# A change to a kernel

A Trainium2 kernel in Tile for eight cores. Each change is traced through the code before it is run; then its result is given, and at the end why.

## The inputs

From the reference program:

~~~python
kernel_name = 'mk_cond_seq_d2_seqx_r4_95e627'
~~~

The reference program's inputs, by name, type and shape, before any split over the cores:

~~~text
x: bfloat16 [4, 512, 288]
cond_1152: bfloat16 [4, 288]
L0_cond_w_adaln: bfloat16 [288, 1728]
L0_cond_b_adaln: bfloat16 [1728]
L0_cond_w_qkv: bfloat16 [288, 864]
L0_cond_b_qkv: bfloat16 [864]
L0_cond_w_proj: bfloat16 [288, 288]
L0_cond_b_proj: bfloat16 [288]
L0_cond_w_gate: bfloat16 [288, 4]
L0_cond_w1: bfloat16 [4, 288, 1152]
L0_cond_b1: bfloat16 [4, 1152]
L0_cond_w2: bfloat16 [4, 1152, 288]
L0_cond_b2: bfloat16 [4, 288]
L1_cond_P: bfloat16 [288, 64]
L1_cond_W: bfloat16 [2016, 288]
L1_cond_b: bfloat16 [2016]
~~~

## The kernel

This version passes the check below. Parts that the changes do not touch are left out, as marked.

~~~python
import concourse.bass as bass
import concourse.tile as tile
from concourse import mybir
F32 = mybir.dt.float32
BF = mybir.dt.bfloat16
U32 = mybir.dt.uint32
I32 = mybir.dt.int32
ALU = mybir.AluOpType
ACTF = mybir.ActivationFunctionType
AX = mybir.AxisListType
C = 288
NH = 16
HD = 18
NE = 4
HID = 1152
NCHOL = (6, 4)
NSIGN = (14, 6)
WARM1 = 60
TAIL0 = 5
NSQ = 4
BIAS = {'ln1': 3000.0, 'const': 2000.0, 'pv1': -4000.0, 'v': -1000.0, 'att0': -8000.0, 'post0': 4000.0, 'moe0': -7000.0, 'gates1': 6000.0, 'comb': -4000.0, 'qk0': 6000.0, 'post1': 16000.0, 'rot': 27000.0, 'qk1': 9000.0, 'moe1': -4000.0, 'pv0': -8000.0, 'skew': -1000.0, 'check': -2000.0, 'tail0': -5000.0, 'chain': 3000.0, 'basis': -4000.0, 'd_b': -7000.0, 'gates0': 1000.0, 'd_q': 1000.0, 'd_x': 12000.0, 'd_p': -15000.0, 'd_e': -24000.0, 'd_v': -17000.0, 'd_a': 2000.0, 'd_w': 6000.0}
class _Op:
    __slots__ = ("eng", "call", "kind", "cost", "deps", "succ", "prio", "done", "start", "idx", "cols", "dma", "mode", "weight", "nm", "banks", "grp")
class Planner:
    LAT = {"PE": 200.0, "DVE": 150.0, "ACT": 150.0, "POOL": 150.0, "SP": 100.0}
    ENG = {"PE": 0, "ACT": 1, "DVE": 2, "POOL": 3, "SP": 4}
    def __init__(self, nc):
        self.ops = []
        self.live = True
        self.filler = None
        self.grp = ""
        self.bias = {}
        self.acc = {}
        self.tags = {}
        self.known = {}
        self.real = {"PE": nc.tensor, "ACT": nc.scalar, "DVE": nc.vector, "POOL": nc.gpsimd, "SP": nc.sync}
    def proxy(self, eng):
        planner = self
        class Proxy:
            def __getattr__(self, m):
                fn = getattr(planner.real[eng], m)
                def call(*a, **kw):
                    if not planner.live:
                        return fn(*a, **kw)
                    planner.add(eng, fn, m, a, kw)
                return call
        return Proxy()
    @staticmethod
    def region(ap):
        t = ap.tensor
        pat = ap.ap
        if "DRAM" in str(ap.space).upper() or not isinstance(ap.offset, int):
            return (t.name, 0, 1 << 30, 0, 1 << 30)
        pstr = pat[0][0]
        if pstr == 0:
            return (t.name, 0, 1 << 30, 0, 1 << 30)
        p0, f0 = ap.offset // pstr, ap.offset % pstr
        hi = f0 + sum(s * (n - 1) for s, n in pat[1:] if s > 0) + 1
        return (t.name, p0, p0 + pat[0][1], f0, hi)
    def add(self, eng, fn, m, a, kw):
        op = _Op()
        op.eng, op.call, op.kind, op.idx = eng, (fn, a, kw), m, len(self.ops)
        op.deps, op.succ, op.done, op.start, op.prio = {}, [], None, None, 0.0
        op.grp = self.grp
        outs = [kw[k] for k in ("out", "accum_out") if k in kw and kw[k] is not None]
        rest = list(a)
        if "out" not in kw:
            outs.append(rest.pop(0))
        ins = [v for v in rest + [v for k, v in kw.items() if k not in ("out", "accum_out")] if hasattr(v, "tensor") and hasattr(v, "offset")]
        if "in_offset" in kw:
            ins.append(kw["in_offset"].ap)
        op.nm = getattr(outs[0].tensor, "source_name", None) or outs[0].tensor.name
        op.banks = {ap.tensor.name for ap in outs + ins if "PSUM" in str(ap.space).upper()}
# ... lines 74 to 78 left out
        for ap in outs:
            self.touch(op, ap, True)
        self.ops.append(op)
    def slot(self, op, ap):
        t = ap.tensor
        tag = getattr(t, "tag", None)
        if tag is None:
            return
        if t.name not in self.known:
            bufs = t.tag_meta.bufs or 1
            hist = self.tags.setdefault(tag, [])
            self.known[t.name] = [h[0] for h in self.acc.get(hist[-bufs], [])] if len(hist) >= bufs else []
            hist.append(t.name)
        for o in self.known[t.name]:
            self.dep(op, o, "war")
    def dep(self, op, o, kind):
        if o is op:
            return
        if o.dma:
            lat = 0.0
        elif o.eng == op.eng and (o.eng == "PE" or kind != "raw"):
            lat = 0.0
        elif o.eng == op.eng:
            lat = 120.0
        else:
            lat = self.LAT[o.eng]
        key = lat if not (lat == 0.0 and o.eng == op.eng and kind != "raw" and not o.dma) else -1.0
        if op.deps.get(o, -2.0) < key:
            op.deps[o] = key
    def touch(self, op, ap, write):
# ... lines 109 to 111 left out
        for o, w, r in hist:
            if not (write or w):
                continue
            same = psum and write and w and o.eng == "PE" and op.eng == "PE"
            if same or (r[1] < p1 and p0 < r[2] and r[3] < f1 and f0 < r[4]):
                self.dep(op, o, "raw" if (w and not write) else "war")
        if write:
            hist[:] = [h for h in hist if not (h[2][1] >= p0 and h[2][2] <= p1 and h[2][3] >= f0 and h[2][4] <= f1) or h[0].eng == "PE" or psum]
        hist.append((op, write, reg))
    def cost(self, op, outs, ins, kw, a):
        def n(ap):
            k = 1
            for s in ap.shape[1:]:
                k *= s
            return k
        N = max([n(outs[0])] + [n(i) for i in ins if op.eng != "PE"])
# ... lines 128 to 140 left out
        elif op.eng == "ACT":
            op.cost = 58.0 + N * 0.833
            if op.kind == "activation" and "Identity" in str(a[2]):
                op.cost = 58.0 + N * 1.0 if not hasattr(kw.get("scale"), "tensor") else 210.0 + N * 0.92
            if op.nm in ("td", "gd"):
                op.cost += 1283.0
        elif op.eng == "DVE":
            two = op.kind in ("scalar_tensor_tensor",)
            op.cost = 70.0 + N * ((1.25 if N > 256 else 1.5 if N > 64 else 1.95) if two else 1.04)
            if op.kind == "tensor_copy" and all("SB" in str(p.space).upper() for p in outs + ins) and N > 16:
                op.cost = 70.0 + N * (0.26 if "bfloat" in str(ins[0].dtype) and "bfloat" in str(outs[0].dtype) else 0.52)
            if op.kind == "tensor_copy" and not all("SB" in str(p.space).upper() for p in outs + ins) and "bfloat" in str(ins[0].dtype) and "bfloat" in str(outs[0].dtype):
                op.cost = 70.0 + N * 0.51
            if op.kind == "memset":
                op.cost = 8.0 + N * 1.04
            sb = all("SB" in str(p.space).upper() for p in outs + ins)
            if op.kind == "tensor_scalar" and not sb and N >= 128:
                op.cost = 120.0 + N * (0.65 if N > 256 and "bfloat" in str(ins[0].dtype) else 1.04)
            if op.kind == "tensor_scalar" and sb and "bfloat" in str(outs[0].dtype) and "bfloat" in str(ins[0].dtype):
                op.cost = 70.0 + N * 0.68
        else:
            op.cost = 60.0 + N * (0.83 if op.kind == "memset" else 1.0 if op.kind == "tensor_copy" else 2.15)
            if kw.get("op") is not None and "pow" in str(kw.get("op")):
                op.cost = 346.0 + 159.0 * min(N, 2) + 50.0 * max(N - 2, 0)
    def plan(self, warm_at=None, hold=110.0):
        ops = self.ops
        for op in ops:
            op.succ = []
        for op in ops:
            for d in op.deps:
                d.succ.append(op)
        for op in reversed(ops):
            c = op.cost if op.cost is not None else max(30.0, op.cols / 1.6)
            tail = 0.0
# ... lines 175 to 177 left out
            op.prio = tail + c
        for op in ops:
            op.prio += self.bias.get(op.grp, 0.0)
        wait = {op: len(op.deps) for op in ops}
        ready = {e: [] for e in self.ENG}
        for op in ops:
            if not wait[op]:
                ready[op.eng].append(op)
# ... lines 186 to 188 left out
        tick, counted, warm, seq, mode = 0, 0.0, False, [], None
        rdy = {}
        last = {}
        def ready_at(op):
            if op not in rdy:
                rdy[op] = max([max(0.0, l) + d.done for d, l in op.deps.items()] + [0.0])
            t = rdy[op]
            for b in op.banks:
                for e2, d in last.get(b, {}).items():
                    if e2 != op.eng:
                        t = max(t, d + self.LAT[e2])
            return t
        left = len(ops)
        while left:
            best = None
# ... lines 204 to 220 left out
            if cost is None:
                k = int(start // tick_len)
                if k != tick and self.filler is None:
                    warm = counted >= 3060 and k == tick + 1
                    tick, counted = k, 0.0
                if self.filler is not None:
                    f = free["PE"]
                    while True:
                        k2 = int(f // tick_len)
                        if k2 != tick:
                            warm = counted >= 3060 and k2 == tick + 1
                            tick, counted = k2, 0.0
                        c = 128.0 / (1.95 if warm else 1.2) + (0.0 if mode == (128, 128) else 70.0)
                        if f + c + 30.0 > start:
# ... lines 235 to 239 left out
                    if k != tick:
                        warm = counted >= 3060 and k == tick + 1
                        tick, counted = k, 0.0
                cost = max(27.0, op.cols / (1.95 if warm else 1.2))
# ... lines 244 to 264 left out
        seq.sort(key=lambda o: o.start)
        self.seq = seq
        return seq
    def forget(self):
        self.ops, self.acc, self.tags, self.known = [], {}, {}, {}
    def make_filler(self, start):
        op = _Op()
        op.eng, op.kind, op.nm, op.start, op.done, op.deps, op.prio, op.idx = "PE", "matmul", "fill", start, start + 66.0, {}, 0.0, -1
        op.call = self.filler
        return op
    def issue(self, seq):
        for op in seq:
            fn, a, kw = op.call
            fn(*a, **kw)
def input_shard_spec():
    return {
        "x": (("core_a", "core_b"), None, None),
        "cond_1152": (("core_a", "core_b"), None),
    }
def kernel(tc, ins, outs):
# ... lines 285 to 296 left out
    pl = Planner(nc)
    V, A, G, T, SY = (pl.proxy(e) for e in ("DVE", "ACT", "POOL", "PE", "SP"))
    from contextlib import ExitStack
    with ExitStack() as st:
# ... lines 301 to 308 left out
        qbank = psQ.tile([128, 512], F32, name="qbank")
        fbank = psQ.tile([128, 512], F32, name="fbank")
        dp = st.enter_context(tc.tile_pool(name="dram", bufs=1, space=bass.MemoryType.DRAM))
        def S_tile(shape, dt, name):
            return psS.tile(shape, dt, name=name, tag="S")
        def A_tile(shape, dt, name):
            return psA.tile(shape, dt, name=name, tag="A")
        _cache = {}
        def one(shape, dt=F32, name=None):
            if name not in _cache:
                _cache[name] = cp.tile(shape, dt, name=name)
            return _cache[name]
        def O_tile(shape, dt, name):
            return psO.tile(shape, dt, name=name, tag="O")
        def R_tile(n):
            if n == 128:
                return qbank[:, 384:512]
            return qbank[:, 288:352]
# ... lines 327 to 338 left out
        pl.grp = "d_x"
# ... lines 340 to 343 left out
        pl.grp = "d_a"
# ... lines 345 to 347 left out
        pl.grp = "d_q"
        SY.dma_start(out=wq_sb[:], in_=wq_src[:, :, 0:576])
        pl.grp = "d_v"
        SY.dma_start(out=wv_sb[:], in_=wq_src[:, :, 576:864])
        pl.grp = "d_w"
# ... lines 353 to 357 left out
        pl.grp = "d_b"
# ... lines 359 to 361 left out
        pl.grp = "d_p"
# ... lines 363 to 369 left out
        pl.grp = "d_e"
# ... lines 371 to 374 left out
        def load_experts(es):
            for e in es:
                SY.dma_start(out=w1_sb[0:96, e], in_=w1[e].rearrange("(c p) h -> p c h", p=96))
                SY.dma_start(out=w2_sb[:, e], in_=w2[e].rearrange("(t p) c -> p t c", p=128))
        SY.dma_start(out=w1_sb[96:97, :, 2, :], in_=b1[None, :, :])
        load_experts((0, 1))
        pl.grp = "const"
# ... lines 382 to 386 left out
        pl.live = False
# ... lines 388 to 390 left out
        pl.live = True
        pl.filler = (nc.tensor.matmul, (fbank[:, 0:128],), dict(lhsT=wrm[:], rhs=wrm[:], start=False, stop=False, skip_group_check=True))
# ... lines 393 to 404 left out
        for c in range(3):
            V.memset(wqk[c][:].rearrange("p k h d -> p (k h d)").bitcast(F32), 0.0)
        qm = one([128, 4, 2, 4, 128], BF, "qm")
        for g in range(4):
            (V if g < 2 else G).memset(qm[:, g].rearrange("p t j q -> p (t j q)").bitcast(F32), 0.0)
        va = one([128, 4, NH, HD + 1], BF, "va")
        V.memset(va[:, :, :, HD:HD + 1], 1.0)
        bpad = one([1, 2, NH, 32], BF, "bpad")
        V.memset(bpad[:].rearrange("p k h d -> p (k h d)").bitcast(F32), 0.0)
# ... lines 414 to 421 left out
        def padded(n, dt=F32):
            t = zf if dt == F32 else zb
            a = _used[dt]
            _used[dt] = a + n
            return t[:, a:a + n]
        def pair(n, dt=F32):
            return [padded(n, dt) for _ in range(2)]
        def ab(ap):
            return ap.rearrange("p (a b) -> p a b", a=2)
        GI, GB = padded(128), padded(128, BF)
# ... lines 432 to 434 left out
        QQ, QB = ab(padded(128)), ab(padded(128, BF))
        RRs = pair(256)
        nXp, nX3p = pair(128)
        td = one([1, 1], F32, "td")
        A.activation(td[:], onef[0:1, :], ACTF.Tanh)
        th = one([96, 3], F32, "th")
        A.activation(th[:], c_col[:], ACTF.Tanh, scale=0.5)
        t2 = one([96, 3], F32, "t2")
        def chain_setup():
            pl.grp = "chain"
            idf = one([64, 64], F32, "idf")
            G.memset(idf[:], 0.0)
            G.affine_select(out=idf[:], in_=idf[:], compare_op=ALU.not_equal, fill=1.0, base=0, pattern=[[-1, 64]], channel_multiplier=1)
            nmask = one([64, 2, 64], F32, "nmask")
            G.memset(nmask[:], 0.0)
            for i in range(2):
                G.affine_select(out=nmask[:, i, :], in_=nmask[:, i, :], compare_op=ALU.is_ge, fill=-1.0, base=0, pattern=[[-1, 64]], channel_multiplier=1)
            nmask2 = one([64, 2, 64], F32, "nmask2")
            G.tensor_scalar(out=nmask2[:], in0=nmask[:], scalar1=0.5, scalar2=None, op0=ALU.mult)
            g_ps = qbank[0:64, 0:64]
            for c in range(3):
                T.matmul(g_ps, lhsT=p_sb[:, c, :], rhs=p_sb[:, c, :], start=(c == 0), stop=(c == 2))
            V.tensor_copy(out=GI[0:64, 0:64], in_=g_ps)
            V.tensor_copy(out=GI[0:64, 64:128], in_=idf[:])
            pt_ps = qbank[0:64, 0:C // 2].bitcast(BF)
            for c in range(3):
                T.transpose(pt_ps[:, c * 96:(c + 1) * 96], p_sb[:, c, :], idb[0:96, 0:96])
            V.tensor_copy(out=GB[0:64, 0:64], in_=g_ps)
            V.tensor_copy(out=GB[0:64, 64:128], in_=idf[:])
            pT = one([64, C], F32, "pT")
            V.tensor_copy(out=pT[:], in_=pt_ps)
        chain_setup()
        pl.grp = "ln1"
        KS = (96, 96, 97)
        G.memset(wad_a[:, :, 576:608], 0.0)
        def wad_of(k, v, more=0):
            if more:
                return (wad_a if v < 2 else wad_b)[0:KS[k], k, (v % 2 if v < 2 else v - 2) * C:]
            return wad_a[0:KS[k], k, v * C:(v + 1) * C] if v < 2 else wad_b[0:KS[k], k, (v - 2) * C:(v - 1) * C]
        def mod_cols(ps, col, v):
            for cc in range(3):
                for k in range(3):
                    T.matmul(ps[:, col + cc:col + cc + 1], lhsT=wad_of(k, v, 1)[:, cc * 96:cc * 96 + 128],
                             rhs=scol[0:KS[k], k:k + 1], start=(k == 0), stop=(k == 2))
        def stats(src, mv, ve, rstd, t0, n):
            for t in range(t0, t0 + n):
                bs = wk.tile([128, 6], F32, name="bs", tag="bs")
                V.bn_stats(out=bs[:], in_=src[:, t, :])
                V.bn_aggr(out=mv[:, t, :], in_=bs[:])
            V.tensor_scalar(out=ve[:, t0:t0 + n], in0=mv[:, t0:t0 + n, 1], scalar1=1e-6, scalar2=None, op0=ALU.add)
            G.tensor_tensor(out=rstd[:, t0:t0 + n], in0=ve[:, t0:t0 + n], in1=mhalf[:, 0:n], op=ALU.pow)
        def normalize(src, xh, mv, rstd, t):
            V.tensor_scalar(out=xh[:, t, :], in0=src[:, t, :], scalar1=mv[:, t, 0:1], scalar2=rstd[:, t:t + 1], op0=ALU.subtract, op1=ALU.mult)
        def normalize_act(src, xh, mv, rstd, t0, n):
            nmr = one([128, n], F32, "nmr")
            V.scalar_tensor_tensor(out=nmr[:], in0=mv[:, t0:t0 + n, 0], scalar=-1.0, in1=rstd[:, t0:t0 + n], op0=ALU.mult, op1=ALU.mult)
            for t in range(t0, t0 + n):
                A.activation(xh[:, t, :], src[:, t, :], ACTF.Identity, scale=rstd[:, t:t + 1], bias=nmr[:, t - t0:t - t0 + 1])
        def modulate(dst, c, ps, m, act):
            if act:
                A.activation(dst[0:96, c, :], ps, ACTF.Identity, scale=m[:, 3 + c:4 + c], bias=m[:, c:c + 1])
            else:
                V.tensor_scalar(out=dst[0:96, c, :], in0=ps, scalar1=m[:, 3 + c:4 + c], scalar2=m[:, c:c + 1], op0=ALU.mult, op1=ALU.add)
        xh1 = one([128, 4, C], BF, "xh1")
        mv1 = one([128, 4, 2], F32, "mv1")
        ve1 = one([128, 4], F32, "ve1")
        rstd1 = one([128, 4], F32, "rstd1")
        m1 = one([96, 6], F32, "m1")
        bcol = one([128, 8], F32, "bcol")
        xmT = one([96, 3, 512], BF, "xmT")
        if True:
            stats(x_sb, mv1, ve1, rstd1, 0, 2)
            stats(x_sb, mv1, ve1, rstd1, 2, 2)
            V.scalar_tensor_tensor(out=t2[:], in0=th[:], scalar=1.0, in1=c_col[:], op0=ALU.add, op1=ALU.mult)
            V.tensor_scalar(out=scol[0:96, :], in0=t2[:], scalar1=0.5, scalar2=None, op0=ALU.mult)
            normalize(x_sb, xh1, mv1, rstd1, 0)
            normalize(x_sb, xh1, mv1, rstd1, 1)
            m1_ps = A_tile([128, 6], F32, "m1_ps")
            mod_cols(m1_ps, 0, 0)
            mod_cols(m1_ps, 3, 1)
            V.tensor_copy(out=bpad[:, :, :, 0:HD], in_=brow[:, 0:576].rearrange("p (k h d) -> p k h d", k=2, d=HD))
            normalize_act(x_sb, xh1, mv1, rstd1, 2, 2)
            V.tensor_tensor(out=m1[:], in0=m1_ps[0:96, :], in1=plus[:], op=ALU.add)
            tp = [(S_tile, S_tile, O_tile)[c]([96, 512], BF, "tp1") for c in range(3)]
            for t in range(4):
                for c in range(3):
                    T.transpose(tp[c][:, t * 128:(t + 1) * 128], xh1[:, t, c * 96:(c + 1) * 96], idb[:])
            bc_ps = A_tile([128, 8], F32, "bc_ps")
            for k in range(2):
                for g in range(4):
                    T.matmul(bc_ps[:, k * 4 + g:k * 4 + g + 1], lhsT=bpad[0:1, k, 4 * g:4 * g + 4, :].rearrange("p h d -> p (h d)"),
                             rhs=ones[0:1, 0:1], start=True, stop=True)
            V.tensor_copy(out=bcol[:], in_=bc_ps[:])
            for c in range(3):
                modulate(xmT, c, tp[c][:], m1, c == 1)
        for c in range(3):
            (G.tensor_copy, A.copy, V.tensor_copy)[c](wqk[c][:, :, :, 0:HD], wq_sb[:, c, 0:576].rearrange("p (k h d) -> p k h d", k=2, d=HD))
        kT = one([128, 4, 512], BF, "kT")
        qT = one([128, 4, 256], BF, "qT")
        def qk_proj(pr, k, n, dst):
            pl.grp = "qk%d" % pr
            if k == 1:
                ks = [(S_tile, O_tile)[b]([128, 512], F32, "ks")[:] for b in range(2)]
            else:
                kb = S_tile([128, 2, 256], F32, "ks")
                ks = [kb[:, b, :] for b in range(2)]
            for b in range(2):
                g = 2 * pr + b
                for c in range(3):
                    T.matmul(ks[b], lhsT=wqk[c][:, k, 4 * g:4 * g + 4, :].rearrange("p h d -> p (h d)"), rhs=xmT[:, c, 0:n], start=(c == 0), stop=(c == 2))
            for b in range(2):
                g = 2 * pr + b
                if b == 0 and k == 1 and pr == 1 or (k == 0 and pr == 0):
                    V.tensor_scalar(out=dst[:, g, :], in0=ks[b], scalar1=bcol[:, 4 * k + g:4 * k + g + 1], scalar2=None, op0=ALU.add)
                else:
                    A.activation(dst[:, g, :], ks[b], ACTF.Identity, bias=bcol[:, 4 * k + g:4 * k + g + 1])
            if k == 0:
                spread(pr)
        def spread(pr):
            for j in range(4):
                r = slice(32 * j, 32 * j + 32)
                (G if pr else V).tensor_copy(out=qm[r, 2 * pr:2 * pr + 2, :, j, :], in_=qT[r, 2 * pr:2 * pr + 2, :].rearrange("p g (t q) -> p g t q", t=2))
        qk_proj(0, 1, 512, kT)
        qk_proj(0, 0, 256, qT)
        pl.grp = "v"
        for t in range(4):
            vs = (A_tile if t % 2 else O_tile)([128, C], F32, "vs")
            for c in range(3):
                T.matmul(vs[:], lhsT=xmT[:, c, t * 128:(t + 1) * 128], rhs=wv_sb[:, c, :], start=(c == 0), stop=(c == 2))
            A.copy(va[:, t, :, 0:HD], vs[:].rearrange("p (h d) -> p h d", d=HD))
        qk_proj(1, 1, 512, kT)
        qk_proj(1, 0, 256, qT)
        SCALE = HD ** -0.5
        wpg = one([96, 3, C], BF, "wpg")
        bpg = one([128, C], F32, "bpg")
        res = one([128, 2, C], F32, "res")
        def true_max():
            mxs = one([128, 2, NH], F32, "mxs")
            with tc.For_i(0, 4, 1) as g:
                for t in range(2):
                    for j in range(4):
                        sq = S_tile([128, 512], F32, "sq")
                        T.matmul(sq[:], lhsT=qm[:, bass.ds(g, 1), t, j, :].rearrange("p a q -> p (a q)"), rhs=kT[:, bass.ds(g, 1), :].rearrange("p a q -> p (a q)"), start=True, stop=True)
                        V.tensor_reduce(out=mxs[:, t, bass.ds(g * 4 + j, 1)], in_=sq[:], axis=AX.X, op=ALU.max)
            nm = one([128, 2, NH], BF, "nm")
            V.tensor_scalar(out=nm[:], in0=mxs[:], scalar1=-1.0, scalar2=None, op0=ALU.mult)
            nmT = one([NH, 256], BF, "nmT")
            np_ = A_tile([NH, 256], BF, "nm_ps")
            for t in range(2):
                T.transpose(np_[:, t * 128:(t + 1) * 128], nm[:, t, :], idb[:])
            V.tensor_copy(out=nmT[:], in_=np_[:])
            for h in range(NH):
                p0 = 32 * (h % 4) + HD
                SY.dma_start(out=qm[p0:p0 + 1, h // 4, :, h % 4, :], in_=nmT[h:h + 1, :])
        x2 = [one([128, 1, C], F32, "x2_%d" % t) for t in range(2)]
        def att_robust():
            oph = zf[:, 128:736].rearrange("p (t h d) -> p t h d", t=2, d=HD + 1)
            with tc.For_i(0, 4, 1) as g:
                for t in range(2):
                    og = O_tile([128, 4, HD + 1], F32, "og")
                    for kp in range(2):
                        sp = S_tile([128, 2, 512], F32, "sp")
                        for k2 in range(2):
                            kc = 2 * kp + k2
                            T.matmul(sp[:, k2, :], lhsT=kT[:, bass.ds(g, 1), kc * 128:(kc + 1) * 128].rearrange("p a q -> p (a q)"),
                                     rhs=qm[:, bass.ds(g, 1), t].rearrange("p a j q -> p (a j q)"), start=True, stop=True)
                        pt = ptp.tile([128, 2, 512], BF, name="pt", tag="pt")
                        A.activation(pt[:], sp[:], ACTF.Exp, scale=SCALE)
                        for j in range(4):
                            for k2 in range(2):
                                T.matmul(og[:, j, :], lhsT=pt[:, k2, j * 128:j * 128 + 128], rhs=va[:, 2 * kp + k2, bass.ds(g * 4 + j, 1), :].rearrange("p a d -> p (a d)"),
                                         start=(kp == 0 and j == 0 and k2 == 0), stop=(kp == 1 and j == 3 and k2 == 1))
                    V.tensor_copy(out=oph[:, t, bass.ds(g * 4, 4), :], in_=og[:])
            for t in range(2):
                post(oph[:, t], t, True)
        def experts_robust(t, n):
            with tc.For_i(0, n, 1) as e:
                hT = hp.tile([128, 9, 128], BF, name="hT", tag="hT")
                for t0, m in ((0, 5), (5, 4)):
                    hs = S_tile([128, 2, 512], F32, "hs")
                    for i in range(m):
                        for c in range(3):
                            K = 97 if c == 2 else 96
                            T.matmul(hs[:, i // 4, (i % 4) * 128:(i % 4) * 128 + 128], lhsT=w1_sb[0:K, bass.ds(e, 1), c, (t0 + i) * 128:(t0 + i + 1) * 128].rearrange("p a q -> p (a q)"),
                                     rhs=xnT[t][0:K, c, :], start=(c == 0), stop=(c == 2))
                    A.activation(hT[:, t0:t0 + m, :].rearrange("p n q -> p (n q)"), hs[:].rearrange("p a q -> p (a q)")[:, 0:m * 128], ACTF.Gelu_apprx_tanh)
                eo = O_tile([128, C], F32, "eo")
                for k in range(9):
                    T.matmul(eo[:], lhsT=hT[:, k, :], rhs=w2_sb[:, bass.ds(e, 1), k, :].rearrange("p a c -> p (a c)"), start=(k == 0), stop=(k == 8))
                V.scalar_tensor_tensor(out=acc[t][:], in0=eo[:], scalar=cw[t][:, bass.ds(e, 1)], in1=acc[t][:], op0=ALU.mult, op1=ALU.add)
            t1_ = wk.tile([128, C], F32, name="t1_", tag="t1_")
            V.tensor_tensor(out=t1_[:], in0=acc[t][:], in1=gl[:], op=ALU.mult)
            V.tensor_tensor(out=x3[t][:], in0=t1_[:], in1=x2[t][:, 0, :], op=ALU.add)
        def att_steps(robust):
            pl.grp = "att0"
            ops = [None, None]
            steps = [(t, g, kp) for t in range(2) for g in range(4) for kp in range(2)]
            pts = {}
            def scores(i):
                t, g, kp = steps[i]
                pl.grp = "att%d" % t
                sp = S_tile([128, 2, 512], F32, "sp")
                for k2 in range(2):
                    kc = 2 * kp + k2
                    T.matmul(sp[:, k2, :], lhsT=kT[:, g, kc * 128:(kc + 1) * 128], rhs=qm[:, g, t].rearrange("p j q -> p (j q)"), start=True, stop=True)
                pt = ptp.tile([128, 2, 512], BF, name="pt", tag="pt")
                A.activation(pt[:], sp[:], ACTF.Exp, scale=SCALE)
                pts[i] = pt
            def weigh(i):
                t, g, kp = steps[i]
                pl.grp = "pv%d" % t
                if i % 8 == 0:
                    ops[t] = O_tile([128, NH, HD + 1], F32, "op%d" % t)
                for j in range(4):
                    for k2 in range(2):
                        T.matmul(ops[t][:, 4 * g + j, :], lhsT=pts[i][:, k2, j * 128:j * 128 + 128], rhs=va[:, 2 * kp + k2, 4 * g + j, :],
                                 start=(i % 8 == 0 and j == 0 and k2 == 0), stop=(i % 8 == 7 and j == 3 and k2 == 1))
            scores(0)
            scores(1)
            for i in range(16):
                if i + 2 < 16:
                    scores(i + 2)
                weigh(i)
                if i == 7:
                    post(ops[0], 0, robust)
            if not robust:
                gd = one([1, 1], BF, "gd")
                A.activation(gd[:], pts[15][0:1, 0, 0:1], ACTF.Gelu_apprx_tanh)
            post(ops[1], 1, robust)
        def post(op, t, robust):
            pl.grp = "post%d" % t
            rl = wk.tile([128, NH], F32, name="rl", tag="rl")
            V.reciprocal(out=rl[:], in_=op[:, :, HD])
            ob = wk.tile([128, C], BF, name="ob", tag="ob")
            V.tensor_tensor(out=ob[:].rearrange("p (h d) -> p h d", d=HD), in0=op[:, :, 0:HD], in1=rl[:].unsqueeze(2).to_broadcast([128, NH, HD]), op=ALU.mult)
            if not robust:
                l = one([128, 2, NH], F32, "l")
                V.tensor_copy(out=l[:, t, :], in_=op[:, :, HD])
            ot_ps = A_tile([96, 3, 128], BF, "ot_ps")
            for c in range(3):
                T.transpose(ot_ps[:, c, :], ob[:, c * 96:(c + 1) * 96], idb[:])
            oT = wk.tile([96, 3, 128], BF, name="oT", tag="oT")
            V.tensor_copy(out=oT[:], in_=ot_ps[:])
            yp = A_tile([128, C], F32, "yp")
            for c in range(3):
                T.matmul(yp[:], lhsT=oT[:, c, :], rhs=wpg[:, c, :], start=(c == 0), stop=(c == 2))
            V.tensor_tensor(out=x2[t][:, 0, :], in0=yp[:], in1=res[:, t, :], op=ALU.add)
            ln2(t)
            pl.grp = "gates%d" % t
            gates(t)
        def softmax_ok():
            l = one([128, 2, NH], F32, "l")
            lo = one([128, 2, NH], F32, "lo")
            V.tensor_scalar(out=lo[:], in0=l[:], scalar1=1e-30, scalar2=None, op0=ALU.is_gt)
            V.scalar_tensor_tensor(out=lo[:], in0=l[:], scalar=1e30, in1=lo[:], op0=ALU.is_lt, op1=ALU.mult)
            ls = one([128, 1], F32, "ls")
            V.tensor_reduce(out=ls[:], in_=lo[:], axis=AX.XY, op=ALU.add)
            V.tensor_scalar(out=ok[:, 0:1], in0=ls[:], scalar1=2.0 * NH - 0.5, scalar2=None, op0=ALU.is_gt)
        def mod_row(v, name):
            ps = A_tile([128, C], F32, name + "_ps")
            for k in range(3):
                T.matmul(ps[:], lhsT=scol[0:KS[k], k:k + 1].to_broadcast([KS[k], 128]), rhs=wad_of(k, v), start=(k == 0), stop=(k == 2))
            t = one([128, C], F32, name)
            A.copy(t[:], ps[:])
            return t
        def prep():
            pl.grp = "prep"
            gm = mod_row(2, "gm")
            G.tensor_tensor(out=wpg[:], in0=wp_sb[:], in1=gm[0:96, :].unsqueeze(1).to_broadcast([96, 3, C]), op=ALU.mult)
            bo_ps = A_tile([128, C], F32, "bo_ps")
            for k in range(3):
                T.matmul(bo_ps[:], lhsT=bv_col[:, k:k + 1].to_broadcast([96, 128]), rhs=wp_sb[:, k, :], start=(k == 0), stop=(k == 2))
            bo = one([128, C], F32, "bo")
            V.tensor_tensor(out=bo[:], in0=bo_ps[:], in1=bp_bc[:], op=ALU.add)
            G.tensor_tensor(out=bpg[:], in0=bo[:], in1=gm[:], op=ALU.mult)
            for t in range(2):
                G.tensor_tensor(out=res[:, t, :], in0=x_sb[:, t, :], in1=bpg[:], op=ALU.add)
            m2_ps = A_tile([128, 6], F32, "m2_ps")
            mod_cols(m2_ps, 0, 3)
            mod_cols(m2_ps, 3, 4)
            m2 = one([96, 6], F32, "m2")
            V.tensor_tensor(out=m2[:], in0=m2_ps[0:96, :], in1=plus[:], op=ALU.add)
            gl = mod_row(5, "gl")
            return m2, gl
        xnT = [one([97, 3, 128], BF, "xnT%d" % t) for t in range(2)]
        for t in range(2):
            G.memset(xnT[t][96:97, 2, :], 1.0)
        cw = [one([128, NE], F32, "cw%d" % t) for t in range(2)]
        acc = [one([128, C], F32, "acc%d" % t) for t in range(2)]
        def ln2(t):
            xh2 = wk.tile([128, 1, C], BF, name="xh2", tag="xh2")
            mv2 = wk.tile([128, 1, 2], F32, name="mv2", tag="mv2")
            ve2 = wk.tile([128, 1], F32, name="ve2", tag="ve2")
            rstd2 = wk.tile([128, 1], F32, name="rstd2", tag="rstd2")
            stats(x2[t], mv2, ve2, rstd2, 0, 1)
            normalize(x2[t], xh2, mv2, rstd2, 0)
            tp = A_tile([96, 3, 128], BF, "tp2")
            for c in range(3):
                T.transpose(tp[:, c, :], xh2[:, 0, c * 96:(c + 1) * 96], idb[:])
            for c in range(3):
                modulate(xnT[t], c, tp[:, c, :], m2, False)
        def gates(t):
            def w(shape, name, dt=F32):
                return wk.tile(shape, dt, name=name, tag=name)
            def b4(ap):
                return ap.to_broadcast([128, NE])
            lg_ps = A_tile([128, NE], F32, "lg_ps")
            for c in range(3):
                T.matmul(lg_ps, lhsT=xnT[t][0:96, c, :], rhs=wg_sb[:, c, :], start=(c == 0), stop=(c == 2))
            lg = w([128, NE], "lg")
            V.tensor_copy(out=lg[:], in_=lg_ps)
            mx = w([128, 2], "mx")
            eq = w([128, 2, NE], "eq")
            lg2 = w([128, NE], "lg2")
            V.tensor_reduce(out=mx[:, 0:1], in_=lg[:], axis=AX.X, op=ALU.max)
            V.tensor_tensor(out=eq[:, 0], in0=lg[:], in1=b4(mx[:, 0:1]), op=ALU.is_equal)
            V.scalar_tensor_tensor(out=lg2[:], in0=eq[:, 0], scalar=-1e30, in1=lg[:], op0=ALU.mult, op1=ALU.add)
            V.tensor_reduce(out=mx[:, 1:2], in_=lg2[:], axis=AX.X, op=ALU.max)
            V.tensor_tensor(out=eq[:, 1], in0=lg2[:], in1=b4(mx[:, 1:2]), op=ALU.is_equal)
            dd = w([128, 1], "dd")
            V.tensor_tensor(out=dd[:], in0=mx[:, 1:2], in1=mx[:, 0:1], op=ALU.subtract)
            ed = w([128, 1], "ed")
            G.tensor_tensor(out=ed[:], in0=econ[:, 0:1], in1=dd[:], op=ALU.pow)
            gg = w([128, 2], "gg")
            den = w([128, 1], "den")
            V.tensor_scalar(out=den[:], in0=ed[:], scalar1=1.0, scalar2=None, op0=ALU.add)
            V.reciprocal(out=gg[:, 0:1], in_=den[:])
            V.tensor_tensor(out=gg[:, 1:2], in0=ed[:], in1=gg[:, 0:1], op=ALU.mult)
            cwa = w([128, NE], "cwa")
            V.tensor_scalar(out=cwa[:], in0=eq[:, 0], scalar1=gg[:, 0:1], scalar2=None, op0=ALU.mult)
            V.scalar_tensor_tensor(out=cw[t][:], in0=eq[:, 1], scalar=gg[:, 1:2], in1=cwa[:], op0=ALU.mult, op1=ALU.add)
            cwh = w([128, NE], "cwh", BF)
            V.tensor_copy(out=cwh[:], in_=cw[t][:])
            ct_ps = A_tile([NE, 128], BF, "ct_ps")
            T.transpose(ct_ps[:], cwh[:], idb[:])
            cwT = w([NE, 128], "cwT", BF)
            V.tensor_copy(out=cwT[:], in_=ct_ps[:])
            b2p = A_tile([128, C], F32, "b2p")
            T.matmul(b2p[:], lhsT=cwT[:], rhs=b2_sb[:], start=True, stop=True)
            A.copy(acc[t][:], b2p[:])
        fin = [one([128, C + 2 - 2 * t], BF, "fin%d" % t) for t in range(2)]
        G.memset(fin[0][:, C:C + 2], 0.0)
        T2 = one([96, 3, C], BF, "T2")
        x3 = [one([128, C], F32, "x3_%d" % t) for t in range(2)]
        yb = [one([128, C], F32, "yb%d" % t) for t in range(2)]
        fpt = []
        def rotate(src, start, stop):
            tp = S_tile([96, 3, 128], BF, "tp3")
            for c in range(3):
                T.transpose(tp[:, c, :], src[:, c * 96:(c + 1) * 96], idb[:])
            xT = wk.tile([96, 3, 128], BF, name="xT", tag="xT")
            V.tensor_copy(out=xT[:], in_=tp[:])
            for c in range(3):
                T.matmul(fpt[0][:], lhsT=xT[:, c, :], rhs=T2[:, c, :], start=(start and c == 0), stop=(stop and c == 2))
        def expert(e, t):
            pl.grp = "moe%d" % t
            hT = hp.tile([128, 9, 128], BF, name="hT", tag="hT")
            for t0, n in ((0, 5), (5, 4)):
                hs = S_tile([128, 2, 512], F32, "hs")
                for i in range(n):
                    for c in range(3):
                        K = 97 if c == 2 else 96
                        T.matmul(hs[:, i // 4, (i % 4) * 128:(i % 4) * 128 + 128], lhsT=w1_sb[0:K, e, c, (t0 + i) * 128:(t0 + i + 1) * 128], rhs=xnT[t][0:K, c, :], start=(c == 0), stop=(c == 2))
                A.activation(hT[:, t0:t0 + n, :].rearrange("p n q -> p (n q)"), hs[:].rearrange("p a q -> p (a q)")[:, 0:n * 128], ACTF.Gelu_apprx_tanh)
            eo = (O_tile if e % 2 or (t == 0 and e == 0) else A_tile)([128, C], F32, "eo")
            for k in range(9):
                T.matmul(eo[:], lhsT=hT[:, k, :], rhs=w2_sb[:, e, k, :], start=(k == 0), stop=(k == 8))
            if e < NE - 1:
                V.scalar_tensor_tensor(out=acc[t][:], in0=eo[:], scalar=cw[t][:, e:e + 1], in1=acc[t][:], op0=ALU.mult, op1=ALU.add)
            elif t == 1:
                tmpb = one([128, C], BF, "tmpb")
                V.scalar_tensor_tensor(out=tmpb[:], in0=eo[:], scalar=cw[t][:, e:e + 1], in1=gl[:], op0=ALU.mult, op1=ALU.mult)
                rotate(tmpb, False, True)
                V.tensor_tensor(out=x3[t][:], in0=tmpb[:], in1=yb[t][:], op=ALU.add)
                V.tensor_tensor(out=fin[t][:, 0:C], in0=fpt[0][:], in1=x3[t][:], op=ALU.add)
            else:
                tmp = wk.tile([128, C], F32, name="tmp", tag="tmp")
                V.scalar_tensor_tensor(out=tmp[:], in0=eo[:], scalar=cw[t][:, e:e + 1], in1=gl[:], op0=ALU.mult, op1=ALU.mult)
                V.tensor_tensor(out=x3[t][:], in0=tmp[:], in1=yb[t][:], op=ALU.add)
            if e == NE - 2:
                t1_ = wk.tile([128, C], F32, name="t1_", tag="t1_")
                V.tensor_tensor(out=t1_[:], in0=acc[t][:], in1=gl[:], op=ALU.mult)
                V.tensor_tensor(out=yb[t][:], in0=t1_[:], in1=x2[t][:, 0, :], op=ALU.add)
                if t == 1:
                    ybb = one([128, C], BF, "ybb")
                    A.copy(ybb[:], yb[t][:])
                    fpt.append(A_tile([128, C], F32, "fpt"))
                    rotate(ybb, True, False)
        def skew():
            pl.grp = "skew"
            tb = one([128, C], F32, "tb")
            A.activation(tb[:], c_bc[:], ACTF.Tanh, scale=0.5)
            sbc = one([128, C], F32, "sbc")
            G.tensor_scalar(out=tb[:], in0=tb[:], scalar1=1.0, scalar2=None, op0=ALU.add)
            G.tensor_tensor(out=sbc[:], in0=tb[:], in1=c_bc[:], op=ALU.mult)
            v_sb = one([126, 16], F32, "v_sb")
            prod = one([126, 4, C], F32, "prod")
            tr = [one([126, 4, C >> (i + 1)], F32, "tr%d" % i) for i in range(3)]
            for qt in range(4):
                for c in range(0, 4, 2):
                    G.tensor_tensor(out=prod[:, c:c + 2, :], in0=w_sb[:, 4 * qt + c:4 * qt + c + 2, :], in1=sbc[0:126, :].unsqueeze(1).to_broadcast([126, 2, C]), op=ALU.mult)
                cur = prod
                for i in range(3):
                    n = C >> (i + 1)
                    G.tensor_tensor(out=tr[i][:], in0=cur[:, :, 0:n], in1=cur[:, :, n:2 * n], op=ALU.add)
                    cur = tr[i]
                V.tensor_reduce(out=v_sb[:, 4 * qt:4 * qt + 4], in_=cur[:], axis=AX.X, op=ALU.add)
            vb = one([126, 16], F32, "vb")
            V.scalar_tensor_tensor(out=vb[:], in0=v_sb[:], scalar=0.5, in1=bW_sb[:], op0=ALU.mult, op1=ALU.add)
            vd = dp.tile([2016, 1], F32, name="vd")
            SY.dma_start(out=vd[:, :].rearrange("(p c) o -> p (c o)", p=126), in_=vb[:])
            load_experts((2, 3))
            ii = one([64, 1], F32, "ii")
            G.iota(ii[:], pattern=[[0, 1]], base=0, channel_multiplier=1, allow_small_or_imprecise_dtypes=True)
            i2 = one([64, 1], F32, "i2")
            G.tensor_scalar(out=i2[:], in0=ii[:], scalar1=-0.5, scalar2=62.5, op0=ALU.mult, op1=ALU.add)
            i3 = one([64, 1], F32, "i3")
# ... lines 852 to 857 left out
        VS = one([64, C], BF, "VS")
        def small(a, b, col, tol, shape):
            d = wk.tile(shape, F32, name="sd", tag="sd%d" % col)
            if b is not None:
                V.tensor_tensor(out=d[:], in0=a, in1=b, op=ALU.subtract)
                a = d[:]
            d2 = wk.tile(shape, F32, name="sd2", tag="se%d" % col)
            r = wk.tile([64, 1], F32, name="sr", tag="sr")
            V.tensor_tensor_reduce(out=d2[:], in0=a, in1=a, scale=1.0, scalar=0.0, op0=ALU.mult, op1=ALU.add, accum_out=r[:])
            V.tensor_scalar(out=ok[0:64, col:col + 1], in0=r[:], scalar1=tol, scalar2=None, op0=ALU.is_lt)
        def fmm(o, l, r, low):
            if low:
                T.matmul(o, lhsT=l, rhs=r, start=True, stop=True)
            else:
                T.matmul(o[0:64], lhsT=l[0:64, 0:64], rhs=r[0:64], start=True, stop=True)
        def basis(robust):
# ... lines 874 to 879 left out
            def diag_of(K):
                q = wk.tile([64, 1], F32, name="q", tag="q")
                V.tensor_tensor_reduce(out=junk[:], in0=K, in1=idf[:], scale=1.0, scalar=0.0, op0=ALU.mult, op1=ALU.add, accum_out=q[:])
                return q
            q = diag_of(GI[0:64, 0:64])
            V.reciprocal(out=dinv[:], in_=q[:])
            KX = GI if robust else GB
# ... lines 887 to 899 left out
            if robust:
                KX = KXs[False][0][0:64, :]
# ... lines 902 to 915 left out
            WT = one([64, 64], F32, "WT")
# ... lines 917 to 929 left out
            def sign_d(K):
                q = wk.tile([64, 1], F32, name="q", tag="q")
                V.tensor_tensor_reduce(out=junk[:], in0=K, in1=idf[:], scale=0.5, scalar=-0.5, op0=ALU.mult, op1=ALU.add, accum_out=q[:])
                D = wk.tile([64, 1], F32, name="D", tag="D")
                V.scalar_tensor_tensor(out=D[:], in0=q[:], scalar=-0.5, in1=q[:], op0=ALU.is_ge, op1=ALU.add)
                V.reciprocal(out=dinv[:], in_=D[:])
                return D
# ... lines 937 to 972 left out
        def rotation(robust):
# ... lines 974 to 985 left out
            def mm_e(l, r, name):
                ps = R_tile(64)
                fmm(ps, l, r, False)
                return ps[0:64]
# ... lines 990 to 996 left out
            def poly(p_, coefs):
                V.tensor_scalar(out=p_, in0=coefs[0][1], scalar1=coefs[0][0], scalar2=None, op0=ALU.mult)
                for cf, m in coefs[1:]:
                    V.scalar_tensor_tensor(out=p_, in0=m, scalar=cf, in1=p_, op0=ALU.mult, op1=ALU.add)
                return p_
# ... lines 1002 to 1005 left out
            RR = ab(RRs[0])
# ... lines 1007 to 1010 left out
            for it in range(nsq):
# ... lines 1012 to 1014 left out
                if it < nsq - 1:
                    RR = ab(RRs[(it + 1) % 2])
                    V.tensor_copy(out=RR[0:64, :, 0:64], in_=rp[0:64])
            RTI = one([64, 64], BF, "RTI")
            V.tensor_tensor(out=RTI[:], in0=rp[0:64, 1, :], in1=idf[:], op=ALU.subtract)
        def combine():
            pl.grp = "comb"
            RTI = one(None, None, "RTI")
            y_ps = qbank[0:64, 0:C]
            T.matmul(y_ps, lhsT=RTI[:], rhs=VS[:], start=True, stop=True)
            y_sb = one([64, C], BF, "y_sb")
            A.copy(y_sb[:], y_ps)
            for c in range(3):
                t2_ps = qbank[0:96, 0:C]
                T.matmul(t2_ps, lhsT=VS[:, c * 96:(c + 1) * 96], rhs=y_sb[:], start=True, stop=True)
                A.copy(T2[:, c, :], t2_ps)
        every = [one([128, 8, C + 2 - 2 * t], BF, "every%d" % t) for t in range(2)]
        dst = out.rearrange("b (h t p) c -> p (b h) t c", h=2, t=2)
        def tail(t):
            x3b = wk.tile([128, C], BF, name="x3b", tag="x3b")
            V.tensor_copy(out=x3b[:], in_=x3[t][:])
            tp = S_tile([96, 3, 128], BF, "tp3")
            for c in range(3):
                T.transpose(tp[:, c, :], x3b[:, c * 96:(c + 1) * 96], idb[:])
            xT = wk.tile([96, 3, 128], BF, name="xT", tag="xT")
            V.tensor_copy(out=xT[:], in_=tp[:])
            fp = A_tile([128, C], F32, "fp")
            for c in range(3):
                T.matmul(fp[:], lhsT=xT[:, c, :], rhs=T2[:, c, :], start=(c == 0), stop=(c == 2))
            V.tensor_tensor(out=fin[t][:, 0:C], in0=fp[:], in1=x3[t][:], op=ALU.add)
        def gather(t, halves=False):
            cuts = [slice(0, 64), slice(64, 128)] if halves else [slice(0, 128)]
            ev = [every[t][c] for c in cuts]
            with tc.collective(replica_groups=[list(range(8))], shared_outs=ev, sems=len(cuts)) as cc:
                for c, e, sem in zip(cuts, ev, cc.sems):
                    cc.remote_dma_broadcast_einops(e, fin[t][c], remote_sem=sem, repeat="R p f -> S p R f")
                for c, e, sem in zip(cuts, ev, cc.sems):
                    cc.wait_inc(sem, 16, acquire=[e])
            for c in cuts:
                SY.dma_start(out=dst[c, :, t, :], in_=every[t][c, :, 0:C])
        bad = one([1, 1], I32, "bad")
        def check():
            softmax_ok()
            ok_ps = qbank[0:1, 0:4]
            T.matmul(ok_ps, lhsT=onef[:], rhs=ok[:], start=True, stop=True)
            okn = one([1, 1], F32, "okn")
            V.tensor_reduce(out=okn[:], in_=ok_ps, axis=AX.X, op=ALU.add)
            V.tensor_scalar(out=fin[0][0:1, C:C + 1], in0=okn[:], scalar1=511.5, scalar2=None, op0=ALU.is_lt)
# ... lines 1063 to 1086 left out
        ORDER = [(e, t) for t in range(2) for e in range(NE)]
        m2, gl = prep()
        main(False)
        pl.bias = BIAS
        seq = pl.plan()
        pl.forget()
        pl.live = False
        cutp = max(i for i, op in enumerate(seq) if op.nm == "fin0") + 1
# ... lines 1095 to 1109 left out
~~~

## The check

Each version is built for the chip and then run in the instruction-level simulator with its race detector on. The run must end, and the outputs must be finite and agree with the reference within bounds. A version can fail by a data race, a semaphore race, a deadlock, NaN or inf, wrong values, a read of memory that it has not written, or a refusal by the build. The simulator fills memory that was never written with NaN and refuses most reads of bytes that still belong to an earlier tile. Tile gives a tile its slot at its first write; tiles of one tag take their slots in the order in which the code first writes them, while other ready work may be reordered; a deadlock over slots is found when the kernel is built.

## Change 1, to the kernel above

~~~diff
--- before.py
+++ after.py
@@ -636,7 +636,12 @@
                 sp = S_tile([128, 2, 512], F32, "sp")
                 for k2 in range(2):
                     kc = 2 * kp + k2
-                    T.matmul(sp[:, k2, :], lhsT=kT[:, g, kc * 128:(kc + 1) * 128], rhs=qm[:, g, t].rearrange("p j q -> p (j q)"), start=True, stop=True)
+                    pass
+                for r in range(4):
+                    for k2 in range(2):
+                        j = (2 * (r // 2) + (r + k2) % 2)
+                        kc = 2 * kp + k2
+                        T.matmul(sp[:, k2, j * 128:(j + 1) * 128], lhsT=kT[32 * j:32 * j + 32, g, kc * 128:(kc + 1) * 128], rhs=qm[32 * j:32 * j + 32, g, t, j, :], start=True, stop=True)
                 pt = ptp.tile([128, 2, 512], BF, name="pt", tag="pt")
                 A.activation(pt[:], sp[:], ACTF.Exp, scale=SCALE)
                 pts[i] = pt
~~~

### Trace

1. The diff has one hunk, in `scores(i)` of `att_steps`.
   - The full-height matmul per `k2` becomes `pass`. The loop that held it now only sets `kc`.
   - A new loop over `r` in 0..3 and `k2` in 0..1 issues eight matmuls. Each has `lhsT=kT[32*j:32*j+32, g, ...]` ([32,128]), `rhs=qm[32*j:32*j+32, g, t, j, :]` ([32,128]) and output `sp[:, k2, j*128:(j+1)*128]`, with `start=True, stop=True`.
   - Tag S, the `pt` tile, the Exp and the pools are unchanged.

2. Index walk of `j = 2*(r//2) + (r+k2)%2`. `sp` is [128,2,512] fp32, so each `k2` plane is 2048 bytes, one bank; call them A (`k2`=0) and B (`k2`=1).
   - r=0: #1 A with j=0, #2 B with j=1.
   - r=1: #3 A with j=1, #4 B with j=0.
   - r=2: #5 A with j=2, #6 B with j=3.
   - r=3: #7 A with j=3, #8 B with j=2.

   Each plane gets j = 0, 1, 2, 3 exactly once. All 512 columns of both banks are written before Exp reads `sp[:]`, so no column stays stale.

3. Is the product still the same? The `V.memset`/`G.memset` pair zeroes `qm`. `spread` then copies `qT[r, ...]` only into `qm[r, ..., j, :]` with `r = slice(32*j, 32*j+32)`. For column block j the rows outside 32j..32j+31 are zero, so the 32-row contraction gives the old sum. In the robust path the maximum row lands at `32*(h%4)+HD`, that is 32j+18, inside the same block. Values close.

4. Are the operands legal? Both start at partition 0, 32, 64 or 96 and span 32 rows. The Trainium skill's TensorE page accepts those starts and takes the row position from them. The output starts at partition 0 with M=128. Every operand is bf16, and the output is 128 fp32 columns inside one bank. Legal by that page.

5. Does `start=True` on four groups per bank damage anything? Each is a complete single-matmul group. The PSUM page says `first_mm` clears the bits of the bank but leaves its data. Disjoint finished columns survive, so accumulation alone does no harm.

6. What orders the eight writes among themselves? In the printed part of `touch`, `same` makes a dependency between PE writes to one PSUM tile, which gives issue order on the PE queue (the head of `touch` is left out). All eight are TensorE instructions, so Tile adds no semaphore wait between them. The removed code used all 128 rows in each matmul, so its two writes, to different banks, could not run side by side in separate row tiles. The new matmuls sit in four row tiles, and the TensorE page says such matmuls run concurrently, with starts about 4 ns apart. The PSUM page says different row tiles may not access one PSUM bank at the same time, and that software must synchronise them.

7. Does the bank alternation provide that separation? Take it pair by pair.
   - #1 (A, rows 0-31) and #2 (B, rows 32-63) overlap in different banks: harmless.
   - #3 (A, rows 32-63) needs the row tile that #2 holds. It therefore queues behind #2, which itself finishes after #1 in program order. That makes #1 against #3 plausibly separate in time.
   - #4 (B, rows 0-31) needs the tile that #1 has released, so it starts beside #3.
   - #5 (A, rows 64-95) uses a tile that none of #1 to #4 holds. It can start directly after #4, while #3 is still streaming its 128 columns into A.

   So #3 and #5 write bank A from different row tiles at once. By the same count #4 (B, rows 0-31) and #6 (B, rows 96-127) meet in B.

8. Could in-order completion save the pair? The TensorE page makes starts and ends monotone, but monotone ends still allow overlap: its packed tiles start about 4 ns apart and run together. 128 columns take about 53 ns warm, so spacing of a few nanoseconds does not separate #3 from #5. Nor does the column split (128:256 against 256:384) help, because the collision is by bank and quadrant and both outputs cover partitions 0-127.

9. Other places. #7 (A, rows 96-127) waits for the tile of #6, and #8 (B, rows 64-95) for that of #5, like the first pair. Exp still depends on every write of `sp`, and `weigh` reads `pts[i]`, not `sp`. The planner may put other PE work between the eight, but nothing printed forces a wait at the r=1 to r=2 step. Parts of `plan` and `cost` are left out; no verdict rests on them.

10. Forecast: indices, values and operand rules hold. The fault is the unordered pair #3/#5 (and #4/#6), which recurs in all 16 steps of the attention. It is a PSUM bank conflict between row tiles and would be met at the first `scores(0)`, before any value could be compared.

Verdict before the run: it fails with a data race (chance of passing: 17 in 100).

### Result

The version failed with a data race.

~~~text
concourse.bass_interp.WorkerRaceCondition: Worker process crashed during simulation: 1 (exit code 1), 2 (exit code 1), 3 (exit code 1), 4 (exit code 1), 5 (exit code 1), 6 (exit code 1), 7 (exit code 1), 8 (exit code 1)
Worker 1 raised bass_rust.PsumBankConflict: PSUM bank conflict (core 0): PE WRITE(sp_311) and the earlier PE WRITE(sp_311) both use PSUM bank 2, partitions 0-31, and nothing orders them: the earlier instruction is PE instruction #302 and engine PE is only synchronized with PE instructions through #276. PSUM collision: two Tensor Engine matmuls from different row tiles (stationary operands at SBUF partitions 0 and 32, tiling mode 32x128) write the same PSUM bank quadrant (partitions 0-127 and 0-127) without ordering. The PE array runs different row tiles of one tiling mode concurrently; on trn2 [cut]
Prior Instruction I-746 :  PE Matmult wait:S[DVE_88]>=60 out=[dt.float32@sp_311_set:[[1024, 128], [1, 128]]] in=[dt.bfloat16@qm_160_set:[[4096, 32], [1, 128]], dt.bfloat16@kT_190_set:[[2048, 32], [1, 128]]] start_tensor_calc=True stop_tensor_calc=True tile_size=(32, 128) tile_position=(0, 0) ldweights=False  layer=timed_kernel
Current Instruction I-751 :  PE Matmult out=[dt.float32@sp_311_set+128:[[1024, 128], [1, 128]]] in=[dt.bfloat16@qm_160_set+131200:[[4096, 32], [1, 128]], dt.bfloat16@kT_190_set+65536:[[2048, 32], [1, 128]]] start_tensor_calc=True stop_tensor_calc=True tile_size=(32, 128) tile_position=(32, 0) ldweights=False  layer=timed_kernel
Prior Instruction Traceback:
File "kernel.py", line 1101, in kernel
pl.issue(seq[:cutp])
File "kernel.py", line 278, in issue
fn(*a, **kw)
~~~

## Trying a fix

The message pairs #1 and #3, which step 7 held plausibly separate, not its #3 and #5. Prior I-746 is j=0, k2=0, tile_position (0, 0). Current I-751 reads qm at +131200 = 32*4096+128 and kT at +65536 = 32*2048, so j=1, k2=0, and writes sp+128. Both use PSUM bank 2 with nothing between them but queue order; PE is synchronized only through #276. The message is cut after "on trn2". The added output `sp[:, k2, j * 128:(j + 1) * 128]` sends four row tiles into each of two banks, so no order of j helps. A repair must give each bank a single row tile. `sp` has two banks, so two 64-row tiles fit, bank chosen by half; `weigh` must then read `pt` in that layout. No other printed matmul group mixes row tiles in one bank.

~~~diff
--- before.py
+++ after.py
@@ -637,10 +637,6 @@
                 for k2 in range(2):
                     kc = 2 * kp + k2
-                    pass
-                for r in range(4):
-                    for k2 in range(2):
-                        j = (2 * (r // 2) + (r + k2) % 2)
-                        kc = 2 * kp + k2
-                        T.matmul(sp[:, k2, j * 128:(j + 1) * 128], lhsT=kT[32 * j:32 * j + 32, g, kc * 128:(kc + 1) * 128], rhs=qm[32 * j:32 * j + 32, g, t, j, :], start=True, stop=True)
+                    for r in range(2):
+                        T.matmul(sp[:, r, k2 * 256:(k2 + 1) * 256], lhsT=kT[64 * r:64 * r + 64, g, kc * 128:(kc + 1) * 128], rhs=qm[64 * r:64 * r + 64, g, t, 2 * r:2 * r + 2, :].rearrange("p j q -> p (j q)"), start=True, stop=True)
                 pt = ptp.tile([128, 2, 512], BF, name="pt", tag="pt")
                 A.activation(pt[:], sp[:], ACTF.Exp, scale=SCALE)
@@ -653,5 +649,5 @@
                 for j in range(4):
                     for k2 in range(2):
-                        T.matmul(ops[t][:, 4 * g + j, :], lhsT=pts[i][:, k2, j * 128:j * 128 + 128], rhs=va[:, 2 * kp + k2, 4 * g + j, :],
+                        T.matmul(ops[t][:, 4 * g + j, :], lhsT=pts[i][:, j // 2, k2 * 256 + (j % 2) * 128:k2 * 256 + (j % 2) * 128 + 128], rhs=va[:, 2 * kp + k2, 4 * g + j, :],
                                  start=(i % 8 == 0 and j == 0 and k2 == 0), stop=(i % 8 == 7 and j == 3 and k2 == 1))
             scores(0)
~~~

Rows 0-63 now write only bank 0 of `sp` and rows 64-127 only bank 1, so concurrent row tiles never share a bank. Four matmuls of 256 columns fill all 1024 columns, and `qm` is zero outside each 32-row block, so sums hold. PSUM use is unchanged. The new risk is the permuted `pt`, matched in `weigh`; `gd` only reads one element for its table. Slot reuse waits for Exp. The left-out planner lines must accept 64-row operands, which is likely. Chance of passing: 87 in 100.

The patched version passed the check.

The run confirms that two 64-row tiles, one per bank, clear the check and that the permuted `pt` still gives right values; the patched version was not run on a chip. It cures the fault and adds no wait. It gives up the change's four 32-row tiles for two. The cause's "A repair must give each bank a single row tile" is too strong: a real wait between the writes would also do. The forecast's "which is likely" was a guess at left-out planner lines.

## Why change 1 failed

The deciding rule is in the PSUM page and the message: different row tiles of one tiling mode may not write one bank and quadrant without synchronisation; and by the Tile page two TensorE instructions get queue order only. Before the change each plane was written by one full-height matmul, so no bank saw two row tiles within a `sp`.

A chip can be harmed: that page measured error 1004 for such writes at 4 or more columns per matmul, and these have 128. How far this exact pair overlaps on a chip was not run.

The trace in hindsight. Step 6 decided it. Step 7 is wrong to set a pair aside by calling "#1 against #3 plausibly separate in time": queueing behind the same row tile is not an ordering the checker or a skill page grants. It also never weighs #2 against #4, which are unordered in bank B in the same way. Step 9 repeats that reasoning for #7 and #8 with "like the first pair"; bank A gets j=0, 1, 2, 3 and bank B j=1, 0, 3, 2 with no wait between. Step 10 is false in "The fault is the unordered pair #3/#5 (and #4/#6)": the reported pair is #1/#3, and #3/#5 is unordered too but comes later. The failing run stopped before values were compared. The patched version contracts 64 rows, so its pass bears out the zeros outside each half that step 3 relies on, but does not test the 32-row contraction itself.

To carry over. When a matmul is split into row tiles, list for each PSUM bank and 32-partition quadrant the row tiles that write it. Two different row tiles of one tiling mode that write the same bank and quadrant need a wait or an explicit drain between them, or outputs in different banks or quadrants. Disjoint columns and queue order supply no such wait, and alternating banks does not help while each bank still gets several row tiles.
